# A change to a kernel

A Trainium2 kernel in Tile. Each change is traced through the code before it is run; then its result is given, and at the end why.

## The inputs

From the reference program:

~~~python
kernel_name = 'mk_sandwich_d2_jaxref_r8_67a172'
~~~

The reference program's inputs, by name, type and shape:

~~~text
L0_attn_x: float32 [16, 256, 128]
L0_attn_wq: float32 [128, 128]
L0_attn_wkv: float32 [256, 128]
L0_attn_wo: float32 [128, 128]
L0_attn_gamma: float32 [128]
L0_attn_beta: float32 [128]
L0_ffn_in_proj_w: float32 [384, 128]
L0_ffn_in_proj_b: float32 [384]
L0_ffn_out_w: float32 [128, 128]
L0_ffn_out_b: float32 [128]
L0_ffn_ln1_g: float32 [128]
L0_ffn_ln1_b: float32 [128]
L0_ffn_router_w: float32 [8, 128]
L0_ffn_router_b: float32 [8]
L0_ffn_w1: float32 [8, 128, 128]
L0_ffn_b1: float32 [8, 128]
L0_ffn_w2: float32 [8, 128, 128]
L0_ffn_b2: float32 [8, 128]
L0_ffn_ln2_g: float32 [128]
L0_ffn_ln2_b: float32 [128]
L1_attn_ln_g: float32 [128]
L1_attn_ln_b: float32 [128]
L1_attn_W_in: float32 [128, 256]
L1_attn_conv_w: float32 [128, 1, 4]
L1_attn_conv_b: float32 [128]
L1_attn_dt_w: float32 [128, 128]
L1_attn_dt_b: float32 [128]
L1_attn_B_w: float32 [128, 16]
L1_attn_C_w: float32 [128, 16]
L1_attn_log_A: float32 [128]
L1_attn_D_param: float32 [128]
L1_attn_W_out: float32 [128, 128]
L1_ffn_w1_w: float32 [512, 128]
L1_ffn_w1_s: float32 [512]
L1_ffn_w2_w: float32 [512, 128]
L1_ffn_w2_s: float32 [512]
L1_ffn_h1_w: float32 [512, 512]
L1_ffn_h1_s: float32 [512]
L1_ffn_h2_w: float32 [512, 512]
L1_ffn_h2_s: float32 [512]
L1_ffn_w3_w: float32 [128, 512]
L1_ffn_w3_s: float32 [128]
~~~

## The kernel

This version passes the check below. Parts that the changes do not touch are left out, as marked.

~~~python
import math
from contextlib import ExitStack, contextmanager
import concourse.bass as bass
import concourse.tile as tile
from concourse import mybir
from concourse.masks import make_identity
from concourse._compat import with_exitstack
F32 = mybir.dt.float32
F32R = mybir.dt.float32r
I32 = mybir.dt.int32
BF16 = mybir.dt.bfloat16
AF = mybir.ActivationFunctionType
ALU = mybir.AluOpType
AX = mybir.AxisListType
PSUM = bass.MemoryType.PSUM
P = 128
NS = 16
# ... lines 18 to 20 left out
NE = 8
DS = 16
KC = 4
G = 4
NG = NS // G
GN = G * P
EPS = 1e-5
BIG = 1e30
BK = 32
def bc(ap, dims):
    return bass.AP(ap.tensor, ap.offset, [list(ap.ap[0])] + [list(d) for d in dims])
@with_exitstack
def sandwich_kernel(ctx: ExitStack, tc: tile.TileContext, I: dict, out: bass.AP):
    nc = tc.nc
    V, S, PL, PE = nc.vector, nc.scalar, nc.gpsimd, nc.tensor
    x = I["x"]
    const = ctx.enter_context(tc.tile_pool(name="const", bufs=1))
    w_pool = [None]
    small = ctx.enter_context(tc.tile_pool(name="small", bufs=4))
    ps_mm = ctx.enter_context(tc.tile_pool(name="ps_mm", bufs=5, space=PSUM))
    ps_sc = ctx.enter_context(tc.tile_pool(name="ps_sc", bufs=2, space=PSUM))
    ps_x = ctx.enter_context(tc.tile_pool(name="ps_x", bufs=1, space=PSUM))
    def mm_tile():
        return ps_mm.tile([P, GN], F32, tag="mm", name="mm")
# ... lines 45 to 51 left out
    X = const.tile([P, 2, NS, P], F32, name="X")
# ... lines 53 to 57 left out
    ident = const.tile([P, P], F32, name="ident")
# ... lines 59 to 61 left out
    def load(name, shape=None, src=None, q=None, pool=None):
        pool = pool or w_pool[0]
        src = I[name] if src is None else src
        t = pool.tile(list(shape or src.shape), F32, name="c_" + name)
        (q or nc.sync).dma_start(out=t, in_=src)
        return t
    def load_row(name):
        n = I[name].shape[0]
        return load(name, [P, n], I[name].partition_broadcast(P))
    def load_col(name):
        return load(name, [P, 1], I[name].rearrange("(p o) -> p o", o=1))
    def pool(name, bufs=1, side="left", space=None):
        kw = {} if space is None else {"space": space}
        return tc.tile_pool(name=name, bufs=bufs, side=side, reuse_waits="tile", **kw)
    def weave(jobs, every=1, newest_first=False):
        jobs, active, t = list(jobs), [], 0
        while jobs or active:
            if jobs and t % every == 0:
                active.append(jobs.pop(0))
            for g in active[::-1] if newest_first else list(active):
                try:
                    next(g)
                except StopIteration:
                    active.remove(g)
            t += 1
            yield
    def run(jobs, done):
        jobs = list(jobs)
        while jobs:
            for job in list(jobs):
                name, before, g = job
                if done.issuperset(before):
                    mark = next(g, 0)
                    done.add(name if mark == 0 else mark)
                    if mark == 0:
                        jobs.remove(job)
    def keep(v, base, ch, pattern):
        PL.affine_select(
            out=v, in_=v, compare_op=ALU.is_ge, fill=0.0, base=base, pattern=pattern, channel_multiplier=ch
        )
    def row(t, n=G):
        return bc(t, [[0, n], [1, P]])
    def moments(st, n, rs=None):
        m, var, t, r = (small.tile([P, n], F32, tag=f"{x}{n}", name=f"{x}{n}") for x in ("mom", "var", "tmp", "rs"))
        rs = r if rs is None else rs
        V.tensor_tensor(t, st[:, :, 1], st[:, :, 4], ALU.subtract)
# ... lines 108 to 112 left out
        PL.tensor_scalar(rs, var, 1.0, EPS, ALU.mult, ALU.add)
        PL.tensor_tensor(rs, rs, mhalf[:, :n], ALU.pow)
        return m, var, rs
    def stats(src):
        n = len(src)
        st = small.tile([P, n, 6], F32, tag=f"st{n}", name="st")
        for i in range(n):
            V.bn_stats(st[:, i, :], src[i])
        if n > 4:
            return moments(st, n)
        mv = small.tile([P, n, 2], F32, tag=f"mv{n}", name="mv")
        for i in range(n):
            V.bn_aggr(mv[:, i, :], st[:, i, :])
        rs = small.tile([P, n], F32, tag=f"rs{n}", name="rs")
        PL.tensor_scalar(rs, mv[:, :, 1], 1.0, EPS, ALU.mult, ALU.add)
        PL.tensor_tensor(rs, rs, mhalf[:, :n], ALU.pow)
        return mv[:, :, 0], mv[:, :, 1], rs
    def apply_norm(dst, src, m, k, on_act=False):
        n = len(src)
        if on_act:
            nm = small.tile([P, n], F32, tag=f"nm{n}", name="nm")
            V.scalar_tensor_tensor(nm, m, -1.0, k, ALU.mult, ALU.mult)
        for i in range(n):
            if on_act:
                S.activation(dst[:, i, :], src[i], AF.Identity, bias=nm[:, i : i + 1], scale=k[:, i : i + 1])
            else:
                V.tensor_scalar(dst[:, i, :], src[i], m[:, i : i + 1], k[:, i : i + 1], ALU.subtract, ALU.mult)
    def blocks(t):
        return [t[:, i, :] for i in range(t.shape[1])]
    def norm(dst, src, on_act=False):
        m, _, rs = stats(blocks(src))
        apply_norm(dst, blocks(src), m, rs, on_act)
    def affine(t, g_row, b_row):
        PL.tensor_tensor(t, t, row(g_row), ALU.mult)
        PL.tensor_tensor(t, t, row(b_row), ALU.add)
    def transposed(src):
        ps = mm_tile()
        for i in range(G):
            PE.transpose(ps[:, i * P : (i + 1) * P], src[:, i, :], ident)
# ... lines 152 to 154 left out
    def flat(t):
        return t.rearrange("p g d -> p (g d)")
    def residual(c, g, y, src=None):
        xs = X[:, c, g * G : (g + 1) * G, :]
        norm(y, y if src is None else src, on_act=True)
        PL.tensor_tensor(xs, xs, y, ALU.add)
    def block_mask(pool, size):
        t = pool.tile([P, P // size], F32, name="of_block")
        PL.memset(t, 1.0)
        keep(t, 0, 1, [[-size, P // size]])
        keep(t, size - 1, -1, [[size, P // size]])
        return t
    def head_mask(pool):
        heads = pool.tile([P, 2, 8], F32, name="heads")
        PL.memset(heads, 1.0)
        keep(heads, 0, 1, [[-64, 2], [-HD, 8]])
        keep(heads, HD - 1, -1, [[64, 2], [HD, 8]])
        t = pool.tile([P, 8], F32, name="of_head")
        V.tensor_reduce(t, heads.rearrange("p r h -> p h r"), AX.X, ALU.max)
        return t
    def block_ident(pool):
        one = pool.tile([P, BK], F32, name="id32")
        V.tensor_reduce(one, ident.rearrange("p (r i) -> p i r", i=BK), AX.X, ALU.max)
        four = pool.tile([P, 4, BK], BF16, name="id4")
        V.tensor_copy(four, bc(one, [[0, 4], [1, BK]]))
        return one, four
    qk_scale = 1.0 / math.sqrt(HD)
# ... lines 182 to 187 stand in the diff
    TW = {"tw1T": (1, 4 * P), "tw2T": (1, 4 * P), "th1T": (4, 4 * P), "th2T": (4, 4 * P), "tw3T": (4, P)}
    def tern_src(n):
        return I[n].rearrange("(k p) o -> p k o", p=P)
    tmp = ExitStack()
    tmp_pool = tmp.enter_context(pool("tmp"))
    raw = tmp_pool.tile([P, 3 * GN + 8 * GN], F32, name="raw")
    o = 0
    for n, (k, w) in TW.items():
        for i in range(0, k, max(1, GN // w)):
            nc.sync.dma_start(
                out=raw[:, o : o + GN].rearrange("p (k o) -> p k o", o=w), in_=tern_src(n)[:, i : i + GN // w, :]
            )
            o += GN
    of_block = block_mask(const, BK)
    of_head = head_mask(const)
    id32, id4 = block_ident(const)
    early = const.tile([P, 1], F32, name="early")
    V.tensor_reduce(early, id32[:, 0:WIN], AX.X, ALU.max)
    oow_f = tmp_pool.tile([P, 4, QW], F32, name="oow_f")
    PL.memset(oow_f, 1.0)
    keep(oow_f, 0, 1, [[-BK, 4], [0, QW]])
    keep(oow_f, BK - 1, -1, [[BK, 4], [0, QW]])
    keep(oow_f, -1, -1, [[BK, 4], [1, QW]])
    keep(oow_f, WIN, 1, [[-BK, 4], [-1, QW]])
    oow1 = tmp_pool.tile([P, QW], F32, name="oow1")
    V.tensor_reduce(oow1, oow_f.rearrange("p r q -> p q r"), AX.X, ALU.max)
    oow = const.tile([P, QW], BF16, name="oow")
    V.tensor_scalar(oow, oow1, 1.0, BIG, ALU.subtract, ALU.mult)
    ahead = [None] * NG
    def first_stats(g):
        tiles = [X[:, c, g * G + i, :] for c in range(2) for i in range(G)]
        m, _, rs = stats(tiles)
        ahead[g] = [(m[:, c * G : (c + 1) * G], rs[:, c * G : (c + 1) * G]) for c in range(2)]
    for g in range(NG):
        first_stats(g)
    bits = const.tile([P, 1], I32, name="bits")
    any_bit = raw[:, 0:GN].bitcast(I32)
    for i in range(1, 11):
        V.tensor_tensor(any_bit, any_bit, raw[:, i * GN : (i + 1) * GN].bitcast(I32), ALU.bitwise_or)
    V.tensor_scalar(any_bit, any_bit, 0xFFF, None, ALU.bitwise_and)
    V.tensor_reduce(bits[:, 0:1], any_bit, AX.X, ALU.max)
    rest = const.tile([P, 2], F32, name="rest")
    V.tensor_copy(rest[:, 0:1], bits[:, 0:1])
    ps = mm_tile()
    PE.transpose(ps[0:1, :P], rest[:, 0:1], ident)
    V.tensor_reduce(rest[0:1, 1:2], ps[0:1, :P], AX.X, ALU.max)
    V.tensor_copy(bits[0:1, 0:1], rest[0:1, 1:2])
    tmp.close()
    with_rest = nc.values_load(bits[0:1, 0:1], min_val=0, max_val=0xFFF)
    def layers(exact):
        done = set()
        stacks = {n: ExitStack() for n in ("w", "a", "b", "h0", "m", "c", "d")}
        B_w = C_w = C_rep = W_in = W_out = conv_b = D_col = conv_w = dtB_w = dt_b = elsewhere = gamma = beta = half_of = inT = outT = in_b = ln_g = ln_b = m_in = m_out = m_same = mg = negA = s1 = s2 = sh1 = sh2 = s3 = same = same_block = x_b = None
        wc = stacks["w"].enter_context(pool("wc"))
        ag, ad = (stacks["a"].enter_context(pool(n, b)) for n, b in (("ag", 2), ("ad", 3)))
        bh0 = stacks["h0"].enter_context(pool("bh0", 1, "right"))
        ba = stacks["h0"].enter_context(pool("ba", 2, "right"))
        carry = ag.tile([P, NS // 2, 4, 2, HD], F32, name="carry", bufs=1)
        def scores(qe, kT, tau, s, r):
            rows = slice(r * 64, (r + 1) * 64)
            ps = sc_tile()[:, : 8 * QW].rearrange("p (h q) -> p h q", q=QW)
            PE.matmul(
                ps,
                lhsT=id4.rearrange("p j i -> p (j i)"),
                rhs=bc(oow, [[0, 8], [1, QW]]),
# ... lines 253 to 267 left out
            S.activation(tau[:, o : o + 8 * QW], ps.rearrange("p h q -> p (h q)"), AF.Sigmoid, scale=qk_scale)
# ... lines 269 to 280 left out
        def gather(ps, msgT, c, pair):
            m1 = ad.tile([P, 2, 4, 8, HD], F32, tag="m1", name="m1", bufs=2)
# ... lines 283 to 285 left out
            else:
                first = m1[:, 0, :, 0::4, :]
# ... lines 288 to 292 left out
        def front(c, g, u):
            n0 = g * G
# ... lines 295 to 297 left out
            m, rs = ahead[g][c]
# ... lines 299 to 357 left out
        def tail(c, g, u):
# ... lines 359 to 363 left out
            m, _, rs = stats(blocks(y))
# ... lines 365 to 368 left out
            m, _, rs = stats(blocks(y))
            yield
            apply_norm(y, blocks(y), m, rs, on_act=True)
            xs = X[:, c, g * G : (g + 1) * G, :]
            PL.tensor_tensor(xs, xs, y, ALU.add)
            yield
        def window_attention():
            index = [(c, g) for c in range(2) for g in range(NG)]
# ... lines 377 to 386 left out
            before = None
            for n in range(2 * len(units) + 1):
# ... lines 389 to 411 left out
                before = now
# ... lines 413 to 420 left out
        xb_h, xT_h = [], []
        def cross_tiles(pool):
            xb_h.append(pool.tile([P, NS, P], F32, name="xb"))
            xT_h.append(pool.tile([P, P, NS], F32, name="xTh"))
        cross_tiles(bh0)
        def cross_front(c, g):
            n0 = g * G
            xin = [X[:, c, n0 + i, :] for i in range(G)]
            m, _, rs = stats(xin)
# ... lines 430 to 474 left out
        def cross_scores(u, r):
            if r == 0:
                u["at"] = ba.tile([P, 2, 2, 8, BK], F32, tag="at", name="at")
# ... lines 478 to 509 left out
        def cross_values(u):
            at, ve = u["at"], u["ve"]
# ... lines 512 to 548 left out
        def cross_attention():
# ... lines 550 to 552 left out
            for n in range(16 + 2):
# ... lines 554 to 556 left out
                if n + 1 < 16:
                    if n == 7:
                        while not done.issuperset([("K", 1, g) for g in range(NG)]):
# ... lines 560 to 565 left out
                yield ("X", 0) if n == 9 else None
# ... lines 567 to 574 left out
        def constants():
            nonlocal B_w, C_w, C_rep, W_in, W_out, conv_b, D_col, conv_w, dtB_w, dt_b, elsewhere, gamma, beta, half_of, inT, outT, in_b, ln_g, ln_b, m_in, m_out, m_same, mg, negA, s1, s2, sh1, sh2, s3, same, same_block, x_b
            w_pool[0] = wc
            gamma, beta = load_row("gamma"), load_row("beta")
            inT, outT = load("inT"), load("outT")
            in_b = load("in_b", [P, 3], I["in_b"].rearrange("(k p) -> p k", p=P))
            x_b = load_row("out_b")
            ln_g, ln_b = load_col("ln_g"), load_col("ln_b")
            W_in = load("W_in")
            conv_w = load("conv_w")
            conv_b, D_col = load_col("conv_b"), load_col("D")
            dt_b = load_row("dt_b")
            dtB_w = wc.tile([P, P + DS], F32, name="dtB_w")
            nc.sync.dma_start(out=dtB_w[:, 0:P], in_=I["dt_w"])
            nc.sync.dma_start(out=dtB_w[:, P:], in_=I["B_w"])
            B_w, C_w = load("B_w"), load("C_w")
            W_out = load("W_out")
            s1, s2, sh1, sh2 = (load(n) for n in ("s1", "s2", "sh1", "sh2"))
            s3 = load_col("s3")
            negA = load_row("log_A")
            for _ in range(6):
                yield
            bv = ag.tile([P, P], F32, name="bv", bufs=1)
            V.tensor_copy(bv, bc(in_b[:, 2:3], [[0, P]]))
            ps = mm_tile()
# ... lines 600 to 602 left out
            V.tensor_copy(same_block, bc(of_block, [[1, 4], [0, HD]]))
            half_of = wc.tile([P, 2], F32, name="half_of")
            V.tensor_reduce(half_of, id32.rearrange("p (a b) -> p a b", b=NS), AX.X, ALU.max)
            elsewhere = wc.tile([P, 2, NS], BF16, name="elsewhere")
            V.tensor_scalar(elsewhere, bc(half_of, [[1, 2], [0, NS]]), 1.0, BIG, ALU.subtract, ALU.mult)
# ... lines 608 to 610 left out
            S.activation(negA, negA, AF.Exp)
            V.tensor_scalar(negA, negA, -1.0, None, ALU.mult)
            min_f = ag.tile([P, 4, P], F32, name="min_f", bufs=1)
            mout_f = ag.tile([P, 4 * 64 + P], F32, name="mout_f", bufs=1)
# ... lines 615 to 618 left out
            for i, h in enumerate(HALF):
                nb, w = P // (2 * h), 2 * h
                if h > 1:
                    v = min_f[:, i, :].rearrange("p (b x) -> p b x", x=w)
                    keep(v, -1, 1, [[-w, nb], [-1, w]])
                    keep(v, h - 1, -1, [[w, nb], [0, w]])
                v = mout_f[:, 64 * i : 64 * i + 64].rearrange("p (b y) -> p b y", y=h)
                keep(v, -h, 1, [[-w, nb], [0, h]])
                keep(v, h, -1, [[w, nb], [1, h]])
                v = mg[:, i, :].rearrange("p (b y) -> p b y", y=h)
                keep(v, 0, 1, [[-w, nb], [0, h]])
                keep(v, h - 1, -1, [[w, nb], [0, h]])
            v = min_f[:, 3, :].rearrange("p (n x) -> p n x", x=TS)
            keep(v, -1, 1, [[-TS, 8], [-1, TS]])
            keep(v, TS - 1, -1, [[TS, 8], [0, TS]])
            v = mout_f[:, 256:].rearrange("p (n x) -> p n x", x=TS)
            keep(v, 0, 1, [[-TS, 8], [0, TS]])
            keep(v, 0, -1, [[TS, 8], [1, TS]])
            same = wc.tile([P, 8], F32, name="same")
            PL.memset(same, 1.0)
            keep(same, 0, 1, [[-TS, 8]])
            keep(same, TS - 1, -1, [[TS, 8]])
            m_in = wc.tile([P, 4, P], F32R, name="m_in")
            m_out = wc.tile([P, 4 * 64 + P], F32R, name="m_out")
            m_same = wc.tile([P, 8, TS], F32R, name="m_same")
            V.tensor_copy(flat(m_in), flat(min_f))
            V.tensor_copy(m_out, mout_f)
            V.tensor_copy(m_same, bc(same, [[1, 8], [0, TS]]))
            C_rep = wc.tile([P, 8, DS], F32, name="C_rep")
            V.tensor_copy(C_rep, bc(C_w, [[0, 8], [1, DS]]))
            C_rep = flat(C_rep)
# ... lines 650 to 672 stand in the diff
            V.tensor_scalar(is_hi[:, 1:2], is_hi[:, 0:1], -1.0, 1.0, ALU.mult, ALU.add)
            V.tensor_copy(b2p, b2)
# ... lines 675 to 692 stand in the diff
                    else:
# ... lines 694 to 725 stand in the diff
            of_e = [[1, NS], [0, NE]]
            V.tensor_tensor(
                pb, ps[:, : NS * NE].rearrange("p (i e) -> p i e", e=NE), bc(rout_b, [[0, NS], [1, NE]]), ALU.add
            )
            V.tensor_reduce(r1, pb, AX.X, ALU.max)
            V.tensor_tensor(pb, pb, bc(r1, of_e), ALU.subtract)
            S.activation(flat(pb), flat(pb), AF.Exp)
            yield
            V.tensor_reduce(r1, pb, AX.X, ALU.add)
            V.reciprocal(r1, r1)
            V.tensor_tensor(pb, pb, bc(r1, of_e), ALU.mult)
            for i in range(NS):
                V.max(v[:, i, :], pb[:, i, :])
            second = bc(v[:, 0, 1:2], [[8, NS], [0, NE]])
            V.tensor_tensor(gt, pb, second, ALU.is_gt)
            V.tensor_tensor(q, pb, second, ALU.is_equal)
            V.tensor_reduce(r1, gt, AX.X, ALU.add)
            V.tensor_tensor_scan(flat(cnt), flat(after_first), flat(q), 0.0, ALU.mult, ALU.add)
            V.tensor_tensor(cnt, cnt, bc(r1, of_e), ALU.add)
# ... lines 745 to 802 stand in the diff
        def third_part():
            nonlocal b2, bg, bd, x_tail, states, rs_h
            stacks["h0"].close()
            b2, bg, bd = (stacks["c"].enter_context(pool(n, b, "right")) for n, b in (("b2", 2), ("bg", 1), ("bd", 1)))
            x_tail = b2.tile([P, NS, KC - 1], F32, name="x_tail", bufs=1)
            states = b2.tile([P, 2, P], F32, name="states", bufs=1)
            rs_h = [b2.tile([P, NS], F32, name=f"rs_h{c}", bufs=1) for c in range(2)]
            PL.memset(x_tail, 0.0)
            yield
        def ssm_in(c, g):
            n0 = g * G
            if g % 2 == 0:
                for of, t in ((xs_q, "xs"), (sz_q, "sz")):
                    of[c, g // 2] = b2.tile([P, 8, P], F32, tag=t, name=t)
            xin = [X[:, c, n0 + i, :] for i in range(G)]
            m, var, rs = stats(xin)
            V.tensor_copy(rs_h[c][:, n0 : n0 + G], rs)
            k = small.tile([P, G], F32, tag="k4", name="k4")
            V.tensor_tensor(k, rs, rs, ALU.mult)
# ... lines 822 to 824 left out
            V.tensor_tensor(k, k, rs, ALU.mult)
            yield
            xl = bg.tile([P, G, P], F32, tag="xl", name="xl", bufs=1)
            apply_norm(xl, xin, m, k)
# ... lines 829 to 831 left out
            S.activation(flat(xT), ps, AF.Identity, bias=ln_b, scale=ln_g)
            yield
            xp = bg.tile([P, G, KC - 1 + P], F32, tag="xp", name="xp")
            ps = mm_tile()
            PE.matmul(ps, lhsT=W_in[:, 0:P], rhs=flat(xT), start=True, stop=True)
            PL.tensor_copy(xp[:, :, 0 : KC - 1], x_tail[:, n0 : n0 + G, :])
            S.copy(xp[:, :, KC - 1 :], ps.rearrange("p (g t) -> p g t", t=P))
            if c == 0:
                PL.tensor_copy(x_tail[:, n0 : n0 + G, :], xp[:, :, P : P + KC - 1])
            ps = mm_tile()
            PE.matmul(ps, lhsT=W_in[:, P : 2 * P], rhs=flat(xT), start=True, stop=True)
            th = bg.tile([P, GN], F32, tag="th", name="th")
            S.activation(th, ps, AF.Tanh)
            V.scalar_tensor_tensor(flat(sz_q[c, g // 2][:, n0 % 8 : n0 % 8 + G, :]), th, 1.0, ps, ALU.add, ALU.mult)
# ... lines 846 to 850 left out
            th = bg.tile([P, GN], F32, tag="th", name="th")
            S.activation(th, flat(cv), AF.Tanh)
# ... lines 853 to 863 left out
        def ssm_quad(c, quad, q):
            sz = sz_q[c, q][:, :, quad * 64 : quad * 64 + 64]
            xs = xs_q[c, q][:, quad * 4 : quad * 4 + 4, :]
            xs_k = flat(xs)
            pd = [sc_tile() for _ in range(2)]
            v = bd.tile([P, 2, 2, P], F32, tag="sp_v", name="sp_v")
            for i in range(4):
                o = pd[i // 2][:, (i % 2) * 144 : (i % 2) * 144 + 144]
                PE.matmul(o, lhsT=xs[:, i, :], rhs=dtB_w, start=True, stop=True)
                if i % 2:
                    V.tensor_tensor(
                        v[:, i // 2], bc(pd[i // 2], [[144, 2], [1, P]]), bc(dt_b, [[0, 2], [1, P]]), ALU.add
                    )
            v = v.rearrange("p a b d -> p (a b d)")
            Bm = bd.tile([P, 4, 8, DS], F32, tag="Bm", name="Bm", bufs=2)
            for i in range(2):
                V.tensor_tensor(
                    Bm[:, 2 * i : 2 * i + 2, :, :],
                    bc(pd[i][:, P:], [[144, 2], [0, 8], [1, DS]]),
                    bc(same, [[0, 2], [1, 8], [0, DS]]),
                    ALU.mult,
                )
            ps = mm_tile()
            PE.matmul(ps[0:DS, :], lhsT=B_w, rhs=xs_k, start=True, stop=True)
            BT = bd.tile([DS, 4, P], F32, tag="BT", name="BT")
            S.copy(flat(BT), ps[0:DS, :])
            ps = mm_tile()
            PE.matmul(ps, lhsT=C_rep, rhs=xs_k, start=True, stop=True)
            CT = bd.tile([DS, 4, P], F32, tag="CT", name="CT")
            S.copy(flat(CT), ps[0:DS, :])
            Cm = bd.tile([P, 4, P], F32, tag="Cm", name="Cm", bufs=2)
            V.tensor_tensor(
                Cm.rearrange("p k (n t) -> p k n t", t=TS),
                ps.rearrange("p (k n t) -> p k n t", n=8, t=TS),
                bc(same, [[0, 4], [1, 8], [0, TS]]),
# ... lines 899 to 901 left out
            e, w, ln = (bd.tile([P, GN], F32, tag=t, name=t) for t in ("sp_e", "sp_w", "sp_ln"))
# ... lines 903 to 951 left out
            E = bd.tile([P, 4, 384], F32, tag="E", name="E")
# ... lines 953 to 969 left out
            first = c == 0 and quad == 0
# ... lines 971 to 1009 left out
        def ssm_out(c, g):
            n0 = g * G
# ... lines 1012 to 1021 left out
            m, _, rs = stats(blocks(y))
            yield
            apply_norm(y, blocks(y), m, rs, on_act=True)
            xs = X[:, c, n0 : n0 + G, :]
            PL.tensor_tensor(xs, xs, y, ALU.add)
            yield
        d1 = None
        def fourth_part():
            nonlocal d1
            stacks["m"].close()
            d1 = stacks["d"].enter_context(pool("d1"))
            yield
        def ffn(c, g):
            n0 = g * G
            xin = [X[:, c, n0 + i, :] for i in range(G)]
            m, _, rs = stats(xin)
            yield
            xn = g_tile(d1, "xn")
            apply_norm(xn, xin, m, rs)
            yield
            ps = transposed(xn)
            if exact:
                xh, xl = (d1.tile([P, GN], F32R, tag=t, name=t) for t in ("xh", "xl"))
                S.copy(xh, ps)
                V.tensor_tensor(xl, ps, xh.bitcast(F32), ALU.subtract)
                parts = [[xh, xl]]
            else:
                xT = g_tile(d1, "xT")
                S.copy(flat(xT), ps)
                parts = [[flat(xT)]]
            yield
            def product(ps, w, o, parts):
                n = len(parts) * len(parts[0])
                i = 0
                for k, xs in enumerate(parts):
                    for xp in xs:
                        PE.matmul(ps, lhsT=w[:, k, o * P : (o + 1) * P], rhs=xp, start=(i == 0), stop=(i == n - 1))
                        i += 1
            def layer(tag, bufs, unit, parts):
                if exact:
                    hi, lo = (d1.tile([P, 4, GN], F32R, tag=tag + t, name=tag + t, bufs=bufs) for t in "hl")
                    for o in range(4):
                        f = d1.tile([P, GN], F32, tag="f", name="f", bufs=2)
                        unit(o, f, parts)
                        if o % 2:
                            V.tensor_copy(hi[:, o, :], f)
                            PL.tensor_tensor(lo[:, o, :], f, hi[:, o, :].bitcast(F32), ALU.subtract)
                        else:
                            S.copy(hi[:, o, :], f)
                            V.tensor_tensor(lo[:, o, :], f, hi[:, o, :].bitcast(F32), ALU.subtract)
                    return [[hi[:, k, :], lo[:, k, :]] for k in range(4)]
                f = d1.tile([P, 4, GN], F32, tag=tag + "h", name=tag, bufs=bufs)
# ... lines 1074 to 1076 left out
            def gate(o, f, parts):
                pa, pb = mm_tile(), mm_tile()
                product(pa, tw["tw1T"], o, parts)
                product(pb, tw["tw2T"], o, parts)
                a = d1.tile([P, GN], F32, tag="a", name="a")
                S.activation(a, pa, AF.Tanh, scale=s1[:, o : o + 1])
                V.scalar_tensor_tensor(a, a, 1.0, pa, ALU.add, ALU.mult)
                V.scalar_tensor_tensor(f, pb, s2[:, o : o + 1], a, ALU.mult, ALU.mult)
            def hidden(wn, sc):
                def unit(o, f, parts):
                    ps = mm_tile()
                    product(ps, tw[wn], o, parts)
                    S.activation(f, ps, AF.Gelu, scale=sc[:, o : o + 1])
# ... lines 1090 to 1092 left out
            yield ("F2", c, g)
# ... lines 1094 to 1100 left out
            ps = mm_tile()
            product(ps, tw["tw3T"], 0, parts)
            yT = g_tile(d1, "xT")
            S.activation(flat(yT), ps, AF.Identity, scale=s3)
            yield
            ps = transposed(yT)
            po = blocks(ps.rearrange("p (j c) -> p j c", c=P))
            m, _, rs = stats(po)
            yield
            y = g_tile(d1, "y")
            apply_norm(y, po, m, rs, on_act=True)
            xs = X[:, c, n0 : n0 + G, :]
            PL.tensor_tensor(xs, xs, y, ALU.add)
            nc.sync.dma_start(
                out=out[n0 : n0 + G, c * P : (c + 1) * P, :].rearrange("n t d -> t n d"),
                in_=X[:, c, n0 : n0 + G, :],
            )
            yield
        groups = [(c, g) for c in range(2) for g in range(NG)]
        quads = [("Q", c, q, i) for c in range(2) for q in range(2) for i in range(2)]
        jobs = [("W", (), window_attention()), ("C", (), constants())]
# ... lines 1122 to 1142 stand in the diff
    with tc.If(with_rest < 1) as is_exact:
        layers(True)
    with is_exact.Else():
        layers(False)
def _arrays(d):
    import numpy as np
    f = lambda name: np.asarray(d[name])
    wkv = f("L0_attn_wkv").reshape(NH, 2, HD, P)
    a, b, s, t = "L0_attn_", "L0_ffn_", "L1_attn_", "L1_ffn_"
    got = {
        "x": f(a + "x"),
        "wqT": f(a + "wq").T,
        "wkT": wkv[:, 0].reshape(P, P).T,
        "wvT": wkv[:, 1].reshape(P, P).T,
        "woT": f(a + "wo").T,
        "gamma": f(a + "gamma"),
        "beta": f(a + "beta"),
        "inT": f(b + "in_proj_w").T,
        "in_b": f(b + "in_proj_b"),
        "outT": f(b + "out_w").T,
        "out_b": f(b + "out_b"),
        "ln1_g": f(b + "ln1_g"),
        "ln1_b": f(b + "ln1_b"),
        "ln2_g": f(b + "ln2_g"),
# ... lines 1167 to 1175 stand in the diff
        "W_in": f(s + "W_in"),
        "conv_w": f(s + "conv_w").reshape(P, KC),
        "conv_b": f(s + "conv_b"),
        "dt_w": f(s + "dt_w"),
        "dt_b": f(s + "dt_b"),
        "B_w": f(s + "B_w"),
        "C_w": f(s + "C_w"),
        "log_A": f(s + "log_A"),
        "D": f(s + "D_param"),
        "W_out": f(s + "W_out"),
        "tw1T": f(t + "w1_w").T,
        "tw2T": f(t + "w2_w").T,
        "th1T": f(t + "h1_w").T,
        "th2T": f(t + "h2_w").T,
        "tw3T": f(t + "w3_w").T,
        "s1": f(t + "w1_s").reshape(4, P).T,
        "s2": f(t + "w2_s").reshape(4, P).T,
        "sh1": f(t + "h1_s").reshape(4, P).T,
        "sh2": f(t + "h2_s").reshape(4, P).T,
        "s3": f(t + "w3_s"),
    }
    return {k: np.ascontiguousarray(v) for k, v in got.items()}
def kernel(**inputs):
    import concourse.bacc as bacc
    from concourse.bass_utils import run_bass_kernel_spmd
# ... lines 1201 to 1205 left out
    out = nc.dram_tensor("out_0", (NS, 2 * P, P), F32, kind="ExternalOutput").ap()
# ... lines 1207 to 1210 left out
~~~

## The check

Each version is built for the chip and then run in the instruction-level simulator with its race detector on. The run must end, and the outputs must be finite and agree with the reference within bounds. A version can fail by a data race, a semaphore race, a deadlock, NaN or inf, wrong values, a read of memory that it has not written, or a refusal by the build. The simulator fills memory that was never written with NaN and refuses most reads of bytes that still belong to an earlier tile. Tile gives a tile its slot at its first write; tiles of one tag take their slots in the order in which the code first writes them, while other ready work may be reordered; a deadlock over slots is found when the kernel is built.

## Change 1, to the kernel above

~~~diff
--- before.py
+++ after.py
@@ -182,6 +182,7 @@
     QW = BK + WIN
     QS = P + WIN
     TS = 16
+    NT = NS + NE - 2
     HALF = (8, 4, 2, 1)
     w_pool[0] = const
     wqT, wkT, wvT, woT = (load(n, q=nc.scalar) for n in ("wqT", "wkT", "wvT", "woT"))
@@ -650,23 +651,21 @@
             yield
         def second_part():
             nonlocal tw_pool, wm, bh1, bm
-            nonlocal routT, rout_b, ln1_g, ln1_b, ln2_g, ln2_b, w1T, w2T, b1T, b2p, of_expert, after_first
+            nonlocal routT, rout_b, ln1_g, ln1_b, ln2_g, ln2_b, b1, b2p, after_first, after_first_n, earlier, ones, iota, row_f, h_dram, o_dram
             stacks["a"].close()
             tw_pool = stacks["b"].enter_context(pool("tw"))
             wm, bh1, bm = (stacks["m"].enter_context(pool(n, b)) for n, b in (("wm", 1), ("bh1", 1), ("bm", 2)))
             cross_tiles(bh1)
             w_pool[0] = wm
             routT, rout_b = load("routT"), load_row("rout_b")
-            ln1_g, ln1_b = load_col("ln1_g"), load_col("ln1_b")
+            ln1_g, ln1_b = load_row("ln1_g"), load_row("ln1_b")
             ln2_g, ln2_b = load_row("ln2_g"), load_row("ln2_b")
-            w1T = load("w1T", [P, NE, P], I["w1T"].rearrange("e i o -> i e o"), nc.gpsimd)
-            w2T = load("w2T", [P, NE, P], I["w2T"].rearrange("e i o -> i e o"), nc.gpsimd)
-            b1T = load("b1T")
+            b1 = load("b1")
             b2 = wm.tile([2 * NE, P], F32, name="b2")
             for i in range(2):
                 nc.gpsimd.dma_start(out=b2[i * NE : (i + 1) * NE, :], in_=I["b2"])
             b2p = wm.tile([2 * NE, P], F32R, name="b2p")
-            b2l = wm.tile([2 * NE, P], F32, name="b2l")
+            b2l = wm.tile([2 * NE, P], F32, tag="once", name="b2l")
             is_hi = wm.tile([2 * NE, 2], F32, name="is_hi")
             PL.memset(is_hi, 1.0)
             keep(is_hi[:, 0:1], NE - 1, -1, [[0, 1]])
@@ -675,18 +674,41 @@
             V.tensor_tensor(b2l, b2, b2p.bitcast(F32), ALU.subtract)
             V.tensor_scalar(b2l, b2l, is_hi[:, 1:2], None, ALU.mult)
             V.scalar_tensor_tensor(b2p, b2p.bitcast(F32), is_hi[:, 0:1], b2l, ALU.mult, ALU.add)
-            of_expert = wm.tile([NE, NE, P], BF16, name="of_expert")
-            V.tensor_copy(of_expert, bc(ident[0:NE, 0:NE], [[1, NE], [0, P]]))
             after_first = wm.tile([P, NS, NE], F32, name="after_first")
             PL.memset(after_first, 1.0)
             PL.memset(after_first[:, :, 0:1], 0.0)
+            after_first_n = wm.tile([P, NE, NS], F32, name="after_first_n")
+            PL.memset(after_first_n, 1.0)
+            PL.memset(after_first_n[:, :, 0:1], 0.0)
+            earlier_f = wm.tile([P, P], F32, tag="once", name="earlier_f")
+            PL.memset(earlier_f, 1.0)
+            keep(earlier_f, -1, -1, [[1, P]])
+            earlier = wm.tile([P, P], BF16, name="earlier")
+            V.tensor_copy(earlier, earlier_f)
+            ones = wm.tile([P, P], BF16, name="ones")
+            V.memset(ones, 1.0)
+            iota_i = wm.tile([P, P], I32, tag="once", name="iota_i")
+            PL.iota(iota_i, [[1, P]], base=0, channel_multiplier=0)
+            iota = wm.tile([P, P], BF16, name="iota")
+            V.tensor_copy(iota, iota_i)
+            of_row = wm.tile([P, 1], I32, name="of_row")
+            PL.iota(of_row, [[0, 1]], base=0, channel_multiplier=1)
+            row_f = wm.tile([P, 2], F32, name="row_f")
+            V.tensor_copy(row_f[:, 0:1], of_row)
+            V.tensor_scalar(of_row, of_row, NE - 1, None, ALU.bitwise_and)
+            V.tensor_copy(row_f[:, 1:2], of_row)
+            h_dram, o_dram = (
+                [stacks["m"].enter_context(tc.tile_pool(name=f"{n}{c}", bufs=1, space=bass.MemoryType.DRAM)).tile(
+                    [k * P, P], F32, name=f"{n}{c}") for c in range(2)]
+                for n, k in (("hd", NS), ("od", NT))
+            )
             yield
         def ternary():
             for n, (k, o) in TW.items():
                 w = tw[n] = tw_pool.tile([P, k, o], F32R if exact else F32, name="w_" + n)
                 for i in range(k):
                     if exact:
-                        t = bm.tile([P, 4 * P], F32, tag="raw", name="raw")[:, :o]
+                        t = bm.tile([P, 4 * P], F32, tag="raw", name="raw", bufs=1)[:, :o]
                         nc.sync.dma_start(out=t, in_=tern_src(n)[:, i, :])
                         yield
                         PL.tensor_copy(w[:, i, :], t)
@@ -694,32 +716,36 @@
                         nc.sync.dma_start(out=w[:, i, :], in_=tern_src(n)[:, i, :])
         tw_pool = wm = bh1 = bm = None
         tw = {}
-        routT = rout_b = ln1_g = ln1_b = ln2_g = ln2_b = w1T = w2T = b1T = b2p = of_expert = after_first = None
-        hT_h, mask_h = {}, {}
-        def before_experts(c, g):
+        routT = rout_b = ln1_g = ln1_b = ln2_g = ln2_b = b1 = b2p = after_first = after_first_n = None
+        earlier = ones = iota = row_f = h_dram = o_dram = None
+        slot_h, from_h, of_h, b1_h, hot_h = {}, {}, {}, {}, {}
+        def h_rows(c, g):
+            return h_dram[c][g * GN : (g + 1) * GN, :].rearrange("(n p) d -> p n d", p=P)
+        def before_experts(c, g, logits):
             n0 = g * G
             ps = mm_tile()
             for i in range(G):
                 PE.matmul(ps[:, i * P : (i + 1) * P], lhsT=xT_h[c][:, :, n0 + i], rhs=outT, start=True, stop=True)
-            h = bm.tile([P, G, P], F32, tag="h", name="h")
-            V.tensor_tensor(h, ps.rearrange("p (n d) -> p n d", d=P), xb_h[c][:, n0 : n0 + G, :], ALU.add)
+            h = xb_h[c][:, n0 : n0 + G, :]
+            V.tensor_tensor(h, ps.rearrange("p (n d) -> p n d", d=P), h, ALU.add)
             m, _, rs = stats(blocks(h))
             yield
-            apply_norm(h, blocks(h), m, rs)
+            for i in range(G):
+                V.scalar_tensor_tensor(h[:, i, :], h[:, i, :], m[:, i : i + 1], ln1_g, ALU.subtract, ALU.mult)
+                V.scalar_tensor_tensor(h[:, i, :], h[:, i, :], rs[:, i : i + 1], ln1_b, ALU.mult, ALU.add)
+            nc.sync.dma_start(out=h_rows(c, g), in_=h)
             yield
             ps = transposed(h)
-            hT = hT_h[c, g] = bm.tile([P, GN], F32, tag="hT", name="hT", bufs=NG + 1)
-            S.activation(hT, ps, AF.Identity, bias=ln1_b, scale=ln1_g)
+            hT = bm.tile([P, GN], F32, tag="hsT", name="hT", bufs=2)
+            S.copy(hT, ps)
+            for i in range(G):
+                o = (n0 + i) * NE
+                PE.matmul(logits[:, o : o + NE], lhsT=hT[:, i * P : (i + 1) * P], rhs=routT, start=True, stop=True)
         def route(c):
-            yield from weave([before_experts(c, g) for g in range(NG)])
-            ps = mm_tile()
-            for i in range(NS):
-                PE.matmul(
-                    ps[:, i * NE : (i + 1) * NE], lhsT=hT_h[c, i // G][:, i % G * P : (i % G + 1) * P], rhs=routT,
-                    start=True, stop=True,
-                )
+            ps = ps_x.tile([P, GN], F32, tag="acc", name="logits")
+            yield from weave([before_experts(c, g, ps) for g in range(NG)])
             pb, q, gt, sel, cnt, v = (
-                small.tile([P, NS, NE], F32, tag="r_" + n, name="r_" + n, bufs=1)
+                bm.tile([P, NS, NE], F32, tag="r_" + n, name="r_" + n, bufs=1)
                 for n in ("pb", "q", "gt", "sel", "cnt", "v")
             )
             r1 = small.tile([P, NS], F32, tag="r1", name="r1")
@@ -745,58 +771,157 @@
             V.scalar_tensor_tensor(sel, cnt, 2.0, q, ALU.is_le, ALU.mult)
             V.tensor_tensor(sel, sel, gt, ALU.add)
             V.tensor_tensor_scan(flat(cnt), flat(after_first), flat(sel), 0.0, ALU.mult, ALU.add)
-            mask = mask_h[c] = small.tile([P, NS, 2, NE], F32, tag="mask", name="mask", bufs=1)
-            for k in range(2):
-                V.scalar_tensor_tensor(mask[:, :, k, :], cnt, 2.0, sel, ALU.is_equal, ALU.mult)
-            yield
-        def experts(c, g):
+            mask = bm.tile([P, NS, NE], BF16, tag="mask", name="mask", bufs=1)
+            V.scalar_tensor_tensor(mask, cnt, 2.0, sel, ALU.is_equal, ALU.mult)
+            yield
+            mask_e = mask.rearrange("p n e -> p e n")
+            ps = mm_tile()
+            PE.matmul(ps[:, 0:P], lhsT=earlier, rhs=mask_e, start=True, stop=True)
+            PE.matmul(ps[:, P : 2 * P], lhsT=ones, rhs=mask_e, start=True, stop=True)
+            upto, all_n = (ps[:, i * P : (i + 1) * P] for i in range(2))
+            at = bm.tile([P, NE, NS], F32, tag="r_at", name="r_at", bufs=1)
+            V.tensor_tensor_scan(flat(at), flat(after_first_n), all_n, 0.0, ALU.mult, ALU.add)
+            ti = bm.tile([P, NE], I32, tag="r_ti", name="r_ti", bufs=1)
+            V.tensor_scalar(ti, bc(at[:, 0, NS - 1 :], [[NS, NE]]), P - 1.0, None, ALU.add)
+            V.tensor_scalar(ti, ti, 7, None, ALU.logical_shift_right)
+            te = bm.tile([P, 2, NE], F32, tag="r_te", name="r_te", bufs=1)
+            V.tensor_copy(te[:, 0, :], ti)
+            V.tensor_tensor_scan(te[:, 1, :], bc(after_first[:, 0, 1:2], [[0, NE]]), te[:, 0, :], 0.0, ALU.mult, ALU.add)
+            V.tensor_tensor(flat(at), flat(at), all_n, ALU.subtract)
+            V.tensor_tensor(flat(at), flat(at), upto, ALU.add)
+            V.tensor_tensor(te[:, 0, :], te[:, 1, :], te[:, 0, :], ALU.subtract)
+            V.scalar_tensor_tensor(at, bc(te[:, 0, :], [[1, NE], [0, NS]]), float(P), at, ALU.mult, ALU.add)
+            V.tensor_tensor(at, at, mask_e, ALU.mult)
+            V.tensor_reduce(r1, at.rearrange("p e n -> p n e"), AX.X, ALU.add)
+            slot = slot_h[c] = small.tile([P, NS], I32, tag="slot", name="slot", bufs=2)
+            V.tensor_copy(slot, r1)
+            ge = bm.tile([P, NT, NE], F32, tag="r_ge", name="r_ge", bufs=1)
+            V.tensor_tensor(ge, bc(iota, [[1, NT], [0, NE]]), bc(te[:, 1, :], [[0, NT], [1, NE]]), ALU.is_ge)
+            et = bm.tile([P, NT], F32, tag="r_et", name="r_et", bufs=1)
+            V.tensor_reduce(et, ge, AX.X, ALU.add)
+            V.tensor_scalar(et, et, NE - 1.0, None, ALU.min)
+            of = of_h[c] = small.tile([1, NT], I32, tag="of", name="of", bufs=2)
+            V.tensor_copy(of, et[0:1, :])
+            hot = hot_h[c] = small.tile([2 * NE, NT], F32R, tag="hot", name="hot", bufs=2)
+            V.tensor_scalar(hot, et[: 2 * NE, :], row_f[: 2 * NE, 1:2], None, ALU.is_equal)
+            yield
+            lh = bm.tile([P, 2, NS], I32, tag="r_lh", name="r_lh", bufs=1)
+            V.tensor_scalar(lh[:, 0, :], slot, P - 1, None, ALU.bitwise_and)
+            V.tensor_scalar(lh[:, 1, :], slot, 7, None, ALU.logical_shift_right)
+            lhb = bm.tile([P, 2, NS], BF16, tag="r_lhb", name="r_lhb", bufs=1)
+            V.tensor_copy(lhb, lh)
+            place = bm.tile([P, NS, P], BF16, tag="place", name="place", bufs=1)
+            V.tensor_tensor(place, bc(iota, [[0, NS], [1, P]]), bc(lhb[:, 0, :], [[1, NS], [0, P]]), ALU.is_equal)
+            number = bm.tile([P, 2, NS, NT], BF16, tag="number", name="number", bufs=1)
+            in_tile = number[:, 0]
+            V.tensor_tensor(in_tile, bc(iota, [[0, NS], [1, NT]]), bc(lhb[:, 1, :], [[1, NS], [0, NT]]), ALU.is_equal)
+            V.tensor_tensor(number[:, 1], in_tile, bc(iota, [[1, NS], [0, NT]]), ALU.mult)
+            V.tensor_scalar(in_tile, in_tile, row_f[:, 0:1], None, ALU.mult)
+            ps = mm_tile()
+            PE.matmul(ps[:, P : P + NT], lhsT=b1, rhs=hot[:NE, :].bitcast(F32), start=True, stop=True)
+            bias = b1_h[c] = small.tile([P, NT], F32, tag="b1", name="b1", bufs=2)
+            V.tensor_copy(bias, ps[:, P : P + NT])
+            ps = mm_tile()
+            po = ps[:, : 2 * NT].rearrange("p (k t) -> p k t", t=NT)
+            for i in range(NS):
+                PE.matmul(po, lhsT=place[:, i, :], rhs=number[:, 0:2, i, :], start=(i == 0), stop=(i == NS - 1))
+            low = bm.tile([P, NT], F32, tag="r_low", name="r_low", bufs=1)
+            V.tensor_copy(low, po[:, 0, :])
+            fr = from_h[c] = small.tile([P, NT], I32, tag="from", name="from", bufs=2)
+            V.scalar_tensor_tensor(fr, po[:, 1, :], float(P), low, ALU.mult, ALU.add)
+            yield
+        def rows_of(index):
+            return bass.IndirectOffsetOnAxis(ap=index, axis=0)
+        def experts(c):
+            def tiles(k):
+                return range(4 * k, min(4 * k + 4, NT))
+            def tokens(k):
+                hs = bm.tile([P, G, P], F32, tag="hs", name="hs", bufs=3)
+                for j, t in enumerate(tiles(k)):
+                    PL.indirect_dma_start(
+                        out=hs[:, j, :], out_offset=None, in_=h_dram[c], in_offset=rows_of(from_h[c][:, t : t + 1])
+                    )
+                return hs
+            def weights(k):
+                ws = []
+                for t in tiles(k):
+                    e = nc.sync.value_load(of_h[c][0:1, t : t + 1], min_val=0, max_val=NE - 1)
+                    w = bm.tile([P, 2, P], F32, tag="wt", name="wt", bufs=8)
+                    nc.sync.dma_start(out=w, in_=I["w12"][bass.ds(e, 1)].rearrange("a i k o -> i (a k) o"))
+                    ws.append(w)
+                return ws
+            def first(hs, ws, k):
+                n = len(ws)
+                ps = mm_tile()
+                for j in range(n):
+                    PE.transpose(ps[:, j * P : (j + 1) * P], hs[:, j, :], ident)
+                hT = bm.tile([P, GN], F32, tag="hsT", name="hsT", bufs=2)
+                S.copy(hT[:, : n * P], ps[:, : n * P])
+                yield
+                ps = mm_tile()
+                he = bm.tile([P, G, P], F32, tag="he", name="he", bufs=2)
+                for j in range(n):
+                    PE.matmul(
+                        ps[:, j * P : (j + 1) * P], lhsT=ws[j][:, 0, :], rhs=hT[:, j * P : (j + 1) * P],
+                        start=True, stop=True,
+                    )
+                    b = b1_h[c][:, 4 * k + j : 4 * k + j + 1]
+                    S.activation(he[:, j, :], ps[:, j * P : (j + 1) * P], AF.Gelu, bias=b)
+                yield
+                ps = mm_tile()
+                for j in range(n):
+                    o, t = ps[:, j * P : (j + 1) * P], 4 * k + j
+                    PE.matmul(o, lhsT=he[:, j, :], rhs=ws[j][:, 1, :], start=True, stop=False)
+                    PE.matmul(o, lhsT=bc(hot_h[c][:, t : t + 1], [[0, P]]), rhs=b2p, start=False, stop=True)
+                oe = bm.tile([P, G, P], F32, tag="oe", name="oe", bufs=2)
+                S.copy(flat(oe)[:, : n * P], ps[:, : n * P])
+                nc.sync.dma_start(
+                    out=o_dram[c][4 * k * P : (4 * k + n) * P, :].rearrange("(n p) d -> p n d", p=P), in_=oe[:, :n, :]
+                )
+                yield
+            n = (NT + 3) // 4
+            hs, ws = [tokens(0)], [weights(0)]
+            yield
+            hs.append(tokens(1))
+            active = []
+            for k in range(n):
+                if k + 2 < n:
+                    hs.append(tokens(k + 2))
+                active.append(first(hs[k], ws[k], k))
+                for r in range(2):
+                    for a in list(active):
+                        if next(a, 0) == 0:
+                            active.remove(a)
+                    if r == 0 and k + 1 < n:
+                        ws.append(weights(k + 1))
+                    yield
+            while active:
+                for a in list(active):
+                    if next(a, 0) == 0:
+                        active.remove(a)
+                yield
+        def after_experts(c, g):
             n0 = g * G
-            hT = hT_h[c, g]
-            ps = mm_tile()
+            h = bm.tile([P, G, P], F32, tag="h", name="h")
+            nc.sync.dma_start(out=h, in_=h_rows(c, g))
+            og = bm.tile([P, G, P], F32, tag="og", name="og")
             for i in range(G):
-                PE.transpose(
-                    ps[: 2 * NE, i * P : (i + 1) * P], mask_h[c][:, n0 + i].rearrange("p k e -> p (k e)"), ident
+                PL.indirect_dma_start(
+                    out=og[:, i, :], out_offset=None, in_=o_dram[c],
+                    in_offset=rows_of(slot_h[c][:, n0 + i : n0 + i + 1]),
                 )
-            mT = bm.tile([2 * NE, GN], F32R, tag="mT", name="mT")
-            S.copy(mT, ps[: 2 * NE, :])
-            off = bm.tile([NE, GN], BF16, tag="off", name="off")
-            V.tensor_scalar(off, ps[:NE, :], 1.0, BIG, ALU.subtract, ALU.mult)
-            yield
-            acc = ps_x.tile([P, GN], F32, tag="acc", name="acc")
-            before = []
-            for r in range(NE // 2 + 1):
-                hes = []
-                for e in range(2 * r, 2 * r + 2) if r < NE // 2 else ():
-                    ps = mm_tile()
-                    PE.matmul(ps, lhsT=w1T[:, e, :], rhs=hT, start=True, stop=False)
-                    PE.matmul(ps, lhsT=of_expert[:, e, :], rhs=off, start=False, stop=True)
-                    he = bm.tile([P, GN], F32, tag="he", name="he", bufs=4)
-                    S.activation(he, ps, AF.Gelu, bias=b1T[:, e : e + 1])
-                    hes.append((e, he))
-                if r == 1:
-                    PE.matmul(acc, lhsT=b2p, rhs=mT, start=True, stop=False)
-                for e, he in before:
-                    PE.matmul(acc, lhsT=w2T[:, e, :], rhs=he, start=False, stop=(e == NE - 1))
-                before = hes
-                if r < NE // 2:
-                    yield ("E3", c, g) if r == NE // 2 - 1 else None
-            V.tensor_tensor(hT, hT, acc, ALU.add)
-            yield
-            ps = mm_tile()
-            for i in range(G):
-                PE.transpose(ps[:, i * P : (i + 1) * P], hT[:, i * P : (i + 1) * P], ident)
-            y = bm.tile([P, G, P], F32, tag="h", name="y")
-            po = blocks(ps.rearrange("p (n d) -> p n d", d=P))
-            m, _, rs = stats(po)
-            yield
-            apply_norm(y, po, m, rs)
-            affine(y, ln2_g, ln2_b)
-            yield
-            m, _, rs = stats(blocks(y))
-            yield
-            apply_norm(y, blocks(y), m, rs, on_act=True)
+            yield
+            V.tensor_tensor(og, og, h, ALU.add)
+            m, _, rs = stats(blocks(og))
+            yield
+            apply_norm(og, blocks(og), m, rs)
+            affine(og, ln2_g, ln2_b)
+            yield
+            m, _, rs = stats(blocks(og))
+            yield
+            apply_norm(og, blocks(og), m, rs, on_act=True)
             xs = X[:, c, n0 : n0 + G, :]
-            PL.tensor_tensor(xs, xs, y, ALU.add)
+            PL.tensor_tensor(xs, xs, og, ALU.add)
             yield
         b2 = bg = bd = x_tail = states = rs_h = None
         xs_q, sz_q = {}, {}
@@ -1122,21 +1247,21 @@
         jobs += [(("K", c, g), [("A", c, g)] + ["2"] * c, cross_front(c, g)) for c, g in groups]
         jobs += [("2", ["W", "C"], second_part()), ("X", [("K", 0, g) for g in range(NG)], cross_attention()), ("T", ["2"], ternary())]
         jobs += [(("R", 0), ["2", ("X", 0)], route(0)), (("R", 1), ["X", ("R", 0)], route(1))]
-        for n, (c, g) in enumerate(groups):
-            before = [("E3",) + groups[n - 1]] if n else []
-            jobs.append((("E", c, g), [("R", c)] + before, experts(c, g)))
+        for c in range(2):
+            jobs.append((("S", c), [("R", c)], experts(c)))
+            jobs += [(("E", c, g), [("S", c)] + [("E", c, g - 2)] * (g > 1), after_experts(c, g)) for g in range(NG)]
         jobs.append(("3", ["X", ("R", 0)], third_part()))
         for c, g in groups:
-            before = [("O", 0, g // 2 * 2 + i) for i in range(2)] if c else []
-            jobs.append((("I", c, g), ["3", ("E", c, g)] + before, ssm_in(c, g)))
+            needs = [("O", 0, g // 2 * 2 + i) for i in range(2)] if c else []
+            jobs.append((("I", c, g), ["3", ("E", c, g)] + needs, ssm_in(c, g)))
         for n, (_, c, q, i) in enumerate(quads):
-            before = [("Q3",) + quads[n - 1][1:]] if n else []
-            jobs.append((quads[n], [("I", c, 2 * q), ("I", c, 2 * q + 1)] + before, ssm_quad(c, i, q)))
+            needs = [("Q3",) + quads[n - 1][1:]] if n else []
+            jobs.append((quads[n], [("I", c, 2 * q), ("I", c, 2 * q + 1)] + needs, ssm_quad(c, i, q)))
         jobs += [(("O", c, g), [("Q", c, g // 2, 1)], ssm_out(c, g)) for c, g in groups]
         jobs.append(("4", ["T"] + [("E", 1, g) for g in range(NG)], fourth_part()))
         for n, (c, g) in enumerate(groups):
-            before = [("F2",) + groups[n - 1]] if n else []
-            jobs.append((("F", c, g), ["4", ("O", c, g)] + before, ffn(c, g)))
+            needs = [("F2",) + groups[n - 1]] if n else []
+            jobs.append((("F", c, g), ["4", ("O", c, g)] + needs, ffn(c, g)))
         run(jobs, done)
         for n in ("d", "b", "w", "c"):
             stacks[n].close()
@@ -1167,9 +1292,8 @@
         "ln2_b": f(b + "ln2_b"),
         "routT": f(b + "router_w").T,
         "rout_b": f(b + "router_b"),
-        "w1T": f(b + "w1").transpose(0, 2, 1),
-        "w2T": f(b + "w2").transpose(0, 2, 1),
-        "b1T": f(b + "b1").T,
+        "w12": np.stack([f(b + "w1").transpose(0, 2, 1), f(b + "w2").transpose(0, 2, 1)], axis=2),
+        "b1": f(b + "b1"),
         "b2": f(b + "b2"),
         "ln_g": f(s + "ln_g"),
         "ln_b": f(s + "ln_b"),
~~~

### Trace

1. Hunks in order.
 - `NT = NS + NE - 2` = 22.
 - `second_part`: per-expert weights, `b1T` and `of_expert` go. In come `b1`, row-form `ln1_g`/`ln1_b`, `after_first_n`, `earlier`, `ones`, `iota`, `row_f`, a shared tag "once" (1 slot), and DRAM tiles `h_dram` (2048 rows) and `o_dram` (2816 rows) per c.
 - `ternary`: "raw" gets 1 slot.
 - `before_experts`/`route`: `h` in place in `xb_h`, stored to `h_dram`; logits in `ps_x` "acc"; new slot arithmetic; tags "hsT", "place", "number", "r_*".
 - `experts(c)`: indirect gathers, weights by register, results to `o_dram`. `after_experts`: gather back.
 - Jobs: "S" added, "E3" dropped, `before` renamed `needs`. `_arrays`: `w12`, `b1`.

2. Are 22 tiles enough? The mask is `cnt == 2` times `sel`, so each token keeps one expert, the second selected in index order. At e = 0 the running count is at most 1, so expert 0 is never kept. Seven experts share 2048 tokens: at most 16 + 6 = 22 tiles. The bound is exact.

3. Slot numbers. `keep(earlier_f, -1, -1, [[1, P]])` keeps j > p, so `upto` counts earlier partitions; `all_n` counts each (e, n). The scan with `after_first_n` restarts at n = 0. `bc(at[:, 0, NS - 1 :], [[NS, NE]])` reads expert totals at elements 15, 31, ..., 127. Total 129 gives (129+127)>>7 = 2; total 0 gives 0. `te[:, 1]` is the inclusive tile sum, and `te[:, 0]` becomes the exclusive one. `at` minus `all_n` plus `upto` plus 128 times the tile start, masked and summed over e, is the slot, at most 2815. Each Vector instruction has one PSUM input, as the Trainium skill's PSUM page requires. The arithmetic holds.

4. Inverse map. `place` is 1 where the slot's low seven bits equal d. `number` holds p and n where the tile matches. Values up to 127 are exact in BF16. Sixteen matmuls accumulate in one bank with `start=(i == 0)`; `fr` = 128n + p agrees with `h_rows` "(n p) d". An unfilled slot gets 0 and gathers token 0: finite, and named by no `slot`. Unused tiles get expert 7 from the min. No index leaves its tensor.

5. Are all DRAM bytes read ever written? The four `before_experts` write all 2048 `h_dram` rows before `route` yields past the weave. `tiles(5)` is range(20, 22), so `experts` writes 4+4+4+4+4+2 = 22 tiles. Both are pool tiles, so Tile orders the gathers behind the stores. The DMA page warns that one queue does not order dependent DMAs; the tracked dependency supplies the semaphore wait.

6. Expert maths. `w12[e]` is (i, 2, o). The first matmul gives [hidden, token], matching per-partition `b1_h`, formed as `b1` (8 x 128) against one-hot `hot[:NE]`. The second gives [token, out]. The bias uses `hot` rows 0-15, where `row_f[:, 1]` is p & 7, so hi and lo parts of `b2p` both add. Both operands of that matmul are written as F32R, and the baseline already mixed F32 and F32R in one group.

7. PSUM bits. Does a later `start=True` in the same bank spoil an earlier group? In `first` stage three, group j has its `stop` before group j+1 starts, and the page says only bits are cleared, not data. Logits are single matmuls on disjoint columns. Nothing is lost.

8. Norm. `(h - m) * ln1_g`, then `* rs + ln1_b`, is the former normalisation plus affine. `xb_h` has its in-place result stored and transposed before `third_part` closes "h0", which waits on ("R", 0).

9. Slots inside one `experts`. `hs` has 3: at k = 1 `tokens(3)` takes the slot of `hs[0]`, transposed at k = 0, r = 0. `wt` has 8: at k = 1, r = 0, `first(0)` runs stage three before `weights(2)` is traced, so four tiles are free. At k = 4 the last two tiles follow the same order. No shortage.

10. Can S1 overlap S0? If X is finished, R1 and S0 start together; R1 takes about 11 steps, so S1 starts near S0's eleventh. Then S0 holds `ws[4]` (4) and `ws[5]` (2); S1's `weights(0)` wants 4 with 2 free. Two loads wait for the stage-three matmuls of `first(4)`, traced later. Do these need S1? They need `he`, `hot` and an mm bank, none behind S1's weights, and S0 has no further `wt` tile. The wait ends. `hs`: S0 transposes `hs[5]` before S1 writes its second and third. `hsT` peaks at one from S0 and one from S1. No cycle.

11. R1 beside S0: `hT` uses "hsT" too, but is written and read in one step, while S0 holds one. Two slots suffice.

12. "acc": logits hold the only `ps_x` slot over several steps, where the old experts also held it over yields. Whether cross attention uses `ps_x` stands in left-out lines; the printed lines show no cycle.

13. "once": `b2l` is last read by the `b2p` update, `earlier_f` by its copy, `iota_i` by its copy; each precedes the next write.

14. Jobs. Is "m" closed before E(0, g) finish? "4" waits only for E(1, g), but S0 and E(0, g) start at least R1's steps ahead with equal lengths, so they are traced first. No remaining job names "E3".

15. Space. `bm` loses roughly 32 KiB and gains roughly 46; `wm` falls about 7 KiB and `small` about 3. Net growth is a few KiB; the total cannot be formed from the printed lines.

16. Operand legality. PL touches no PSUM in the new lines. `rhs=mask_e` is [P, 8, 16] against a 128-column output: equal counts. The step-0 stationary `bc(hot...)` stays within dim 0 plus an element step. `value_load` reads `of` after its tracked write.

17. Forecast: no fault survives. The riskiest new access is the gather from `o_dram` through `slot_h`, closed by `experts` storing all 22 tiles and the bound of step 2. What remains is space, registers and unseen `ps_x` users. The version is expected to pass.

Verdict before the run: it passes the check (chance of passing: 75 in 100).

### Result

The version passed the check.

## Why change 1 passed

A near version deadlocked:

~~~text
DeadlockException: Deadlock detected!
Tile xp_5860 (needed by I-5863, InstTensorCopy from kernel.py::962) is waiting for a slot of tag 'xp' (without tag= or offset=, a tile's tag is its name) of pool 'bg' (bufs=1); all of that tag's slots are held by xp_5844.
Tile og_5154 (needed by I-5157, InstDMACopy from kernel.py::909) is waiting for a slot of tag 'og' (without tag= or offset=, a tile's tag is its name) of pool 'bm' (bufs=2); all of that tag's slots are held by og_5124, og_5139.
[cut]
~~~

From that version to this one:

~~~diff
--- before.py
+++ after.py
@@ -1250,5 +1250,5 @@
         for c in range(2):
             jobs.append((("S", c), [("R", c)], experts(c)))
-            jobs += [(("E", c, g), [("S", c)], after_experts(c, g)) for g in range(NG)]
+            jobs += [(("E", c, g), [("S", c)] + [("E", c, g - 2)] * (g > 1), after_experts(c, g)) for g in range(NG)]
         jobs.append(("3", ["X", ("R", 0)], third_part()))
         for c, g in groups:
~~~

The tightest place is tag `og` in pool `bm`, which has 2 slots. `after_experts` first writes `og` in its first step, through `PL.indirect_dma_start`, and last reads it in its final step at `PL.tensor_tensor(xs, xs, og, ALU.add)`.

Without the extra edge, `("S", c)` releases all four groups in one round. `run` then traces the first steps of four groups back to back, before any later step of group 0. The message shows this: `og_5154` waits while `og_5124` and `og_5139` hold both slots, likely groups 2, 0 and 1. The third tile is asked for before the code that frees the first, and the build found no way on. `xp_5860` waits behind `xp_5844` in the same report. How the two waits join is not shown in the message; likely through data and the first-write order.

The added `[("E", c, g - 2)] * (g > 1)` makes group 2 start only when group 0's generator has ended, and group 3 after group 1. Within one c, at most two `og` tiles are then open at any point of the traced order. Tag `h`, also 2 slots, is covered by the same edge.

The deciding rule, that same-tag tiles take slots in code order and a slot cycle is refused, is a stated rule of the build; the message shows the refusal.

On a chip. No chip run of this version is shown, and a pass in the simulator leaves that open.

The trace in hindsight. The forecast was right, but no step decided it on the real risk: `og` and `h` in `after_experts` were never counted, and step 1 passes over the `g - 2` edge. Steps 9 to 11 count only `hs`, `wt` and `hsT`. Step 14 leaves out that "4" also waits for "T". Step 12 left open whether left-out lines use `ps_x`, and step 15 rested on a space total that cannot be formed; the pass settles both for the build. Step 10's claim that nothing stands behind the second `experts` weights was asserted rather than followed through every queue; the build accepts it.

To carry over. When a change adds generator jobs that hold a tag across yields, count how many can be open at once under the job list's prerequisites, and compare that with the tag's slots for every tag in the body, here among them `og` and `h` with 2.
